# A change to a kernel

A Trainium2 kernel in raw Bass. Each change is traced through the code before it is run; then its result is given, and at the end why.

## The inputs

The reference program's inputs, by name, type and shape:

~~~text
x: float32 [3125, 128]
src: int32 [103125]
dst: int32 [103125]
edge_attr_16: float32 [103125, 16]
edge_weight: float32 [103125]
L0_gnn_W1: float32 [128, 128]
L0_gnn_b1: float32 [128]
L0_gnn_W2: float32 [128, 128]
L0_gnn_b2: float32 [128]
L0_gnn_eps: float32 []
L1_gnn_W1: float32 [128, 128]
L1_gnn_b1: float32 [128]
L1_gnn_W2: float32 [128, 128]
L1_gnn_b2: float32 [128]
L2_gnn_W1: float32 [128, 128]
L2_gnn_att_src1: float32 [8, 16]
L2_gnn_att_dst1: float32 [8, 16]
L2_gnn_b1: float32 [128]
L2_gnn_W2: float32 [128, 128]
L2_gnn_att_src2: float32 [1, 128]
L2_gnn_att_dst2: float32 [1, 128]
L2_gnn_b2: float32 [128]
L3_gnn_Ws: float32 [5, 128, 128]
L3_gnn_bs: float32 [5, 128]
L3_gnn_ews: float32 [5, 128, 16]
L3_gnn_ebs: float32 [5, 128]
~~~

## The kernel

This version passes the check below. Parts that the changes do not touch are left out, as marked.

~~~python
from contextlib import ExitStack, contextmanager
import concourse.bass as bass
from concourse import mybir
F32 = mybir.dt.float32
BF16 = mybir.dt.bfloat16
I16 = mybir.dt.int16
I32 = mybir.dt.int32
ALU = mybir.AluOpType
ACT = mybir.ActivationFunctionType
AX_X = mybir.AxisListType.X
P = 128
N_NODES = 3125
N_EDGES = 103125
D = 128
FE = 16
TILES = -(-N_NODES // P)
NP = TILES * P
STRIP = 5
STRIPS = TILES // STRIP
CS = 3
SW = STRIP * P
BANK = 512
# ... lines 23 to 27 left out
PAIR = 2
RE = 1024
RP = 102
ROWS = RP * RE // ROW
ROW_TILES = -(-ROWS // P)
WD = 2
TW = P // WD
WINDOWS = TILES * TW
LIVE_WINDOWS = -(-N_NODES // WD)
KEYS = WD * TILES
BW = 8
QW = 4
QUADS = 5
HOTS = 3
EC = 36
# ... lines 43 to 48 stand in the diff
CW = CB * CBANKS
HEADS = 8
HC = D // HEADS
LAYERS = 5
# ... lines 53 to 60 left out
LIVE = N_NODES + 1
RISE = 2.0 ** 40
CHUNKS = ((0, 6), (6, 12), (12, 18), (18, TILES))
V_PARTS = tuple((lo, lo + PERIOD) for lo in range(0, TILES, PERIOD))
assert CW >= N_NODES and TILES % STRIP == 0 and RP * RE >= N_EDGES + SLOTS * ROW
assert E_SLAB - EC * P >= N_EDGES and E_SLAB > RP * RE
class Memory:
# ... lines 68 to 70 left out
    def sb(self, name, shape, dtype):
        return self.ctx.enter_context(self.nc.sbuf_tensor(f"{self.phase}_{name}", shape, dtype))
    def ps(self, name, shape, dtype=F32):
        return self.ctx.enter_context(self.nc.psum_tensor(f"{self.phase}_{name}", shape, dtype))
    def sem(self, name):
        self.sems.append(self.nc.alloc_semaphore(f"{self.phase}_{name}"))
        return self.sems[-1]
# ... lines 78 to 82 left out
class Chain:
    def __init__(self, eng, sem, before=0):
        self.eng, self.sem, self.n, self.before = eng, sem, 0, before
    def __call__(self, ins):
        self.n += 1
        ins.then_inc(self.sem, 1)
        self.eng.wait_ge(self.sem, self.before + self.n)
# ... lines 90 to 103 left out
def halves(w):
    return [(0, BANK), (BANK, w)]
def edge_records(nc, a, k):
    with ExitStack() as ctx:
        m = Memory(nc, ctx, "rec")
        src, dst, after = (m.sb(n, [RP, RE], I32) for n in ("src", "dst", "after"))
        w, rest = m.sb("w", [RP, RE], F32), m.sb("rest", [RP, RE], F32)
# ... lines 111 to 116 left out
        one = m.sb("one", [1, 1], F32)
# ... lines 118 to 122 left out
        row = m.sb("row", [1, WINDOWS], F32)
# ... lines 124 to 126 left out
        pS = m.ps("pS", [TW, TILES])
        loaded, lasts, iotas, eps_in, stored = (m.sem(n) for n in ("loaded", "lasts", "iotas", "eps_in", "stored"))
        parts, weights, masks, tile_counted, flagged, turned, chain, row_out, scaled, gaps_done = (
            m.sem(n) for n in ("parts", "weights", "masks", "tile_counted", "flagged", "turned", "chain", "row_out",
                               "scaled", "gaps_done"))
# ... lines 132 to 134 left out
            def _(sp):
                sp.dma_start(last_i[:, :], a["row_last"]).then_inc(lasts, 16)
                for t, v in ((src, a["src"][0:RP * RE]), (dst, a["dst"][0:RP * RE]), (w, a["w"][0:RP * RE]),
                             (after, a["dst"][1:RP * RE + 1])):
                    sp.dma_start(t[:, :], v.rearrange("(p e) -> p e", e=RE)).then_inc(loaded, 16)
                sp.dma_start(eps[:, :], a["eps"].partition_broadcast(P)).then_inc(eps_in, 16)
                sp.wait_ge(parts, 2)
                sp.wait_ge(weights, 4)
                sp.dma_start(k.records.rearrange("(p r) f -> p r f", p=RP),
                             rec[:, :, :].rearrange("p (r e) f -> p r (e f)", e=ROW)).then_inc(stored, 16)
                sp.wait_ge(stored, 16)
# ... lines 146 to 162 left out
            def _(act):
                act.wait_ge(loaded, 64)
                nc.scalar.activation(rec[:, :, 3], w[:, :], ACT.Copy).then_inc(weights, 1)
                act.wait_ge(weights, 2)
                nc.scalar.activation(rec[:, :, 4], rest[:, :], ACT.Copy).then_inc(weights, 1)
                act.wait_ge(tile_counted, ROW_TILES)
                nc.scalar.activation(row[:, :].rearrange("p (b n) -> p b n", b=4), pC[:, :, 0:quarter],
                                     ACT.Copy).then_inc(row_out, 1)
# ... lines 171 to 272 left out
    shape = [P, n // PAIR, KEYS, PAIR]
# ... lines 274 to 279 left out
        ins = dve.tensor_tensor(key_hot[:, :, 1 + f], key_hot[:, :, 0], weight.broadcast_to(shape), ALU.mult)
# ... lines 281 to 285 left out
        ins = pe.matmul(out[:, KEYS:2 * KEYS], low_hot, key_hot[:, f, :], start=False, stop=f == PARTS,
                        skip_group_check=True)
# ... lines 288 to 302 left out
        slab_in, stored = ([m.sem(f"{n}{s}") for s in (0, 1)] for n in ("slab_in", "stored"))
        x_in, keyed, turned, tabs, hot0, hots, quads = (
            m.sem(n) for n in ("x_in", "keyed", "turned", "tabs", "hot0", "hots", "quads"))
# ... lines 306 to 324 left out
        def part_of(n, part):
            return (pw[:, n % QUADS, 0:QW * 2 * KEYS].rearrange("p (w f j) -> p w f j", w=QW, f=2)[:, :, part]
                    .rearrange("p w (t a) -> p a w t", t=WD))
        with nc.Block() as block:
            @block.sync
            def _(sp):
                sp.dma_start(k.x[:, :, :], a["x"].rearrange("(t p) f -> p t f", p=P)).then_inc(x_in, 16)
                for t in range(TILES):
                    sp.wait_ge(v_ready, t + 1)
                    sp.dma_start(k.vT[:, t * P:(t + 1) * P], v[:, t % 2, :]).then_inc(stored[t % 2], 16)
                for s in (0, 1):
                    sp.wait_ge(stored[s], 16 * len(range(s, TILES, 2)))
            @block.gpsimd
            def _(pool):
                for t in range(TILES):
                    if t > 1:
                        pool.wait_ge(turned, t - 1)
                    for j in range(SLOTS):
                        pool.indirect_dma_start(slab[:, t % 2, j * ROW:(j + 1) * ROW, :].rearrange("p e f -> p (e f)"),
                                                None, k.records,
                                                bass.IndirectOffsetOnAxis(ap=k.rows[:, t, j:j + 1], axis=0)
                                                ).then_inc(slab_in[t % 2], 16)
# ... lines 347 to 448 left out
        prev, v = m.sb("prev", [P, BW * WD], F32), m.sb("v", [P, BW * WD], F32)
# ... lines 450 to 452 left out
        moved, idx_ready, slab_in, gathered, keyed, turned, tabs, hot0, hots = (
            m.sem(n) for n in ("moved", "idx_ready", "slab_in", "gathered", "keyed", "turned", "tabs", "hot0", "hots"))
        taken, multiplied, weighted, summed, contracted, prev_in, v_ready, stored = (
            m.sem(n) for n in ("taken", "multiplied", "weighted", "summed", "contracted", "prev_in", "v_ready",
                               "stored"))
# ... lines 458 to 475 left out
        def part_of(part):
            return pw[:, :, part * KEYS:(part + 1) * KEYS].rearrange("p w (t a) -> p a w t", t=WD)
# ... lines 478 to 493 left out
                loops(sp, "sp", nothing, nothing, batch, nothing)
# ... lines 495 to 542 left out
            def _(act):
                def tile(p, t, i, n):
                    act.wait_ge(turned, i + 2)
                    act.wait_ge(hots, n + 1)
                    nc.scalar.activation(tab[:, :, :], pT[:, :, :], ACT.Copy).then_inc(tabs, 1)
                def batch(t, b, i, n):
                    act.wait_ge(multiplied, n + 2)
                    act.wait_ge(contracted, n + 1)
                    nc.scalar.activation(wt[:, :, :, :], part_of(1), ACT.Copy).then_inc(weighted, 1)
                loops(act, "act", nothing, tile, batch, nothing)
# ... lines 553 to 579 left out
def flat(ap):
    return ap.rearrange("p t f -> p (t f)")
# ... lines 582 to 597 left out
        y, sq, out, rest = (m.sb(n, [P, STRIP, D], F32) for n in ("y", "sq", "out", "rest"))
# ... lines 599 to 605 left out
        chain, normed, stored, split = (m.sem(n) for n in ("chain", "normed", "stored", "split"))
# ... lines 607 to 632 left out
            def _(pool):
                for i in range(STRIPS):
                    pool.wait_ge(normed, i + 1)
                    split_strip(pool, split, out, rest, parts, i)
# ... lines 637 to 691 left out
def split_strip(pool, done, x, rest, parts, i):
    link = Chain(pool, done, i * SPLIT_STEPS)
    at = slice(i * STRIP, (i + 1) * STRIP)
    link(pool.tensor_copy(parts[:, 0, at, :], x[:, :, :]))
    link(pool.tensor_tensor(rest[:, :, :], x[:, :, :], parts[:, 0, at, :], ALU.subtract))
    link(pool.tensor_copy(parts[:, 1, at, :], rest[:, :, :]))
    link(pool.tensor_tensor(parts[:, 2, at, :], rest[:, :, :], parts[:, 1, at, :], ALU.subtract))
    assert link.n == SPLIT_STEPS
def aggregate_strip(pe, pA, k, parts, i, features_ready=None, edge_terms=None):
# ... lines 701 to 712 stand in the diff
                                    .rearrange("p a n -> p (a n)"),
                                    start=False, stop=False, skip_group_check=True)
    if edge_terms:
        edge_terms()
    return pe.matmul(pA[:, 0:1], k.zeros[:, 0:P], k.zeros[:, 0:1], start=False, stop=True,
                     skip_group_check=True)
def mean_layer(nc, a, k, parts):
    with ExitStack() as ctx:
        m = Memory(nc, ctx, "mean")
        wT = m.sb("wT", [P, 2, D], F32)
        b1, b2 = m.sb("b1", [P, 1], F32), m.sb("b2", [P, D], F32)
# ... lines 724 to 731 stand in the diff
        places = m.sb("places", [P, P, EG], BF16)
        feat, left = m.sb("feat", [P, 2, EB, FE], F32), m.sb("left", [P, 2, EB, FE], F32)
# ... lines 734 to 743 stand in the diff
        turned, cs_ready, cs_used, agg_out, deg_out = (
            m.sem(n) for n in ("turned", "cs_ready", "cs_used", "agg_out", "deg_out"))
# ... lines 746 to 752 stand in the diff
        half = SW // 2
        FIRST, HIDDEN, SECOND, ROOT = 2, 4, 6, 10
        FINISH, LOAD, STORE = 6, 12, 20
        HB = EC // EB
# ... lines 757 to 759 left out
        def part_of(n, part):
            return eparts[:, n % 2, :, 1 + FE * part:1 + FE * (part + 1)]
        with nc.Block() as block:
            @block.sync
            def _(sp):
                def edges(t):
                    return sp.value_load(k.bases[0:1, t:t + 1], min_val=0, max_val=E_SLAB - EC * P)
                def load_dst(t):
                    if t > 1:
                        sp.wait_ge(hots, (t - 1) * HB)
                    sp.dma_start(dst[:, t % 2, :], a["dst"][bass.ds(edges(t), EC * P)]
                                 .rearrange("(p c) -> p c", c=EC)).then_inc(dst_in[t % 2], 16)
                def load_batch(n):
# ... lines 773 to 776 left out
                        sp.wait_ge(lower, n - 1)
# ... lines 778 to 786 stand in the diff
                for j in (0, 1):
                    sp.dma_start(w[:, j, :], a[f"w{j + 1}_1"]).then_inc(consts, 16)
                with nc.allow_non_contiguous_dma(reason="one value per partition"):
# ... lines 790 to 793 left out
                sp.dma_start(x[:, :, :], strip_of(k.x1, 0)).then_inc(loaded, 16)
# ... lines 795 to 811 stand in the diff
                    link = Chain(dve, deg_out, i * 2)
# ... lines 813 to 819 left out
                    dve.tensor_tensor(aggT[:, :], aggT[:, :], rdeg[:, :], ALU.mult).then_inc(aggT_ready, 1)
# ... lines 821 to 837 left out
                def match(n):
                    t, b = divmod(n, HB)
                    if b == 0:
                        dve.wait_ge(dst_in[t % 2], 16 * (t // 2 + 1))
                        dve.tensor_scalar(key[:, t % 2, 0:EC], dst[:, t % 2, :], float(t * P), None,
                                          ALU.subtract).then_inc(keyed, 1)
                        dve.wait_ge(keyed, t + 1)
                    if n > 1:
                        dve.wait_ge(chunks, n - 1)
                    shape = [P, (EB + 1) // EG, P, EG]
                    of = key[:, t % 2, b * EB:(b + 1) * EB + 1].rearrange("p (g c) -> p g c", c=EG)
                    dve.tensor_tensor(hot[:, n % 2], places[:, :, :].unsqueeze(1).broadcast_to(shape),
# ... lines 850 to 860 stand in the diff
                dve.wait_ge(made, 3)
                match(0)
                dve.wait_ge(w_turned, 1)
                dve.tensor_copy(wT[:, :, :], flatB[:, 0:2 * D].rearrange("p (j f) -> p j f", j=2)).then_inc(w_ready, 1)
# ... lines 865 to 934 left out
            def _(pe):
# ... lines 936 to 947 left out
                def add(n):
# ... lines 949 to 954 left out
                    for part in (0, 1, 2, None):
                        for h in (0, 1):
                            stat = ones[:, :] if part is None else parts[:, part, t, :]
                            ins = pe.matmul((pD if part is None else pA)[:, h, 0:half], stat,
                                            cs[:, n % CS, h * half:(h + 1) * half],
                                            start=t == 0 and part in (0, None), stop=t == TILES - 1 and part in (2, None),
                                            skip_group_check=True)
                    ins.then_inc(cs_used, 1)
                def batch(n):
                    t, b = divmod(n, HB)
                    pe.wait_ge(hots, n + 1)
                    pe.wait_ge(low, n + 1)
# ... lines 967 to 973 stand in the diff
                def first(i):
# ... lines 975 to 1002 left out
def rest_of_sums(nc, a, k):
    with ExitStack() as ctx:
        m = Memory(nc, ctx, "rsum")
        feat, left = m.sb("feat", [P, EB, FE], F32), m.sb("left", [P, EB, FE], F32)
        dst, key = m.sb("dst", [P, EB], I32), m.sb("key", [P, EB], F32)
        tile_at = m.sb("tile_at", [P, TILES], F32)
# ... lines 1009 to 1021 stand in the diff
            with eng.Fori(0, eng.value_load(k.passes[0:1, 8:9], min_val=1, max_val=ROWS // 128 + 2)) as p:
                before(p)
                with eng.Fori(0, eng.value_load(k.passes[0:1, 10:11], min_val=1, max_val=TILES)) as t:
                    with eng.Fori(0, eng.value_load(k.passes[0:1, 11:12], min_val=1, max_val=EC // EB)) as b:
                        body(t, b, eng.snap(done))
                        eng.reg_add(done, done, 1)
        def nothing(p):
            pass
# ... lines 1030 to 1056 stand in the diff
                          allow_small_or_imprecise_dtypes=True)
                pool.iota(iota[:, :], [[1, P]], base=0, channel_multiplier=0,
# ... lines 1059 to 1073 stand in the diff
                    for step, (to, ins) in enumerate((
                            (f[0], (feat, None)), (left[:, :, :], (feat, f[0])),
                            (f[1], (left, None)), (f[2], (left, f[1])))):
                        if step:
                            dve.wait_ge(part, n * (STEPS - 1) + (step + 1))
                            dve.nop(nofuse=True)
                        if ins[1] is None:
                            dve.tensor_copy(to, ins[0][:, :, :]).then_inc(part, 1)
                        else:
                            dve.tensor_tensor(to, ins[0][:, :, :], ins[1], ALU.subtract).then_inc(part, 1)
                    dve.wait_ge(keyed, n + 1)
                    dve.nop(nofuse=True)
                    for c in range(EB):
                        ins = dve.tensor_scalar(hot[:, c, :], iota[:, :], key[:, c:c + 1], None, ALU.is_equal)
# ... lines 1088 to 1097 stand in the diff
                    pe.wait_ge(hots, n + 1)
# ... lines 1099 to 1112 stand in the diff
        m = Memory(nc, ctx, f"lin{g.n}")
        w = m.sb("w", [P, D], F32)
# ... lines 1115 to 1120 left out
        consts, ones_set, turned, xT_ready, xh, tab_ready, terms, chain = (
            m.sem(n) for n in ("consts", "ones_set", "turned", "xT_ready", "xh", "tab_ready", "terms", "chain"))
        loaded, stored = ([m.sem(f"{n}{s}") for s in (0, 1)] for n in ("loaded", "stored"))
# ... lines 1124 to 1205 left out
        rows = m.sb("rows", [TILES, len(shares), heads, P], F32)
        pT = m.ps("pT", [TILES, len(shares), 2 * BANK])
        turned, ready, stored = m.sem("turned"), m.sem("ready"), m.sem("stored")
        with nc.Block() as block:
            @block.tensor
            def _(pe):
                with on_path(pe, k, path):
                    for i, (j, _) in enumerate(shares):
                        by_head = g.att[:, j, :].rearrange("p (t h) -> p h t", h=heads)
                        for h in range(heads):
                            ins = pe.transpose(pT[:, i, h * P:(h + 1) * P], by_head[:, h, :], k.ident[:, :])
                    ins.then_inc(turned, 1)
            @block.scalar
            def _(act):
                with on_path(act, k, path):
                    act.wait_ge(turned, 1)
                    for i in range(len(shares)):
                        nc.scalar.activation(rows[:, i, :, :].rearrange("t h p -> t (h p)"),
                                             pT[:, i, 0:heads * P], ACT.Copy).then_inc(ready, 1)
            @block.sync
            def _(sp):
                with on_path(sp, k, path):
                    for i, (_, dram) in enumerate(shares):
                        sp.wait_ge(ready, i + 1)
                        sp.dma_start(dram.rearrange("h (t p) -> t h p", p=P), rows[:, i, :, :]).then_inc(stored, 16)
                    sp.wait_ge(stored, 16 * len(shares))
# ... lines 1232 to 1235 left out
        row = m.sb("row", [P, NP], F32)
# ... lines 1237 to 1239 left out
        one = m.sb("one", [P, 1], F32)
        bias_set, loaded, far_ready, far_used, kept = (
            m.sem(n) for n in ("bias_set", "loaded", "far_ready", "far_used", "kept"))
        with nc.Block() as block:
            @block.sync
            def _(sp):
                with on_path(sp, k, True):
                    with sp.Fori(0, heads) as h:
                        sp.wait_ge(far_used, h * TILES + 1)
                        sp.dma_start(row[:, :], g.src_rows[bass.ds(h, 1), :].rearrange("a n -> (a n)")
                                     .partition_broadcast(P)).then_inc(loaded, 16)
# ... lines 1251 to 1315 left out
        chain, ends_ready, turned, end_ready, spread = (
            m.sem(n) for n in ("chain", "ends_ready", "turned", "end_ready", "spread"))
# ... lines 1318 to 1335 left out
            def _(pe):
                pe.wait_ge(ends_ready, 1)
                for j in (0, 1):
                    ins = pe.transpose(pT[:, j, :], ends[:, j:j + 1], k.ident[:, :])
                ins.then_inc(turned, 1)
                pe.wait_ge(end_ready, 1)
                pe.matmul(pB[:, :], ones[:, :], end[:, 0:1], start=True, stop=True).then_inc(spread, 1)
# ... lines 1343 to 1346 left out
        identb = m.sb("identb", [P, P], BF16)
        made, turned, upper, lower = m.sem("made"), m.sem("turned"), m.sem("upper"), m.sem("lower")
# ... lines 1349 to 1433 left out
        sums = m.sb("sums", [P, STRIP, w1], F32)
        acc = m.ps("acc", [P, 2, 2 * BANK])
        tab_in, stored = m.sem("tab_in"), m.sem("stored")
        shares_in = [[m.sem(f"shares_in{s}{x}") for x in (0, 1)] for s in (0, 1)]
        exps, larger, weights, steps_done, acc_ready, acc_out = (
            m.sem(n) for n in ("exps", "larger", "weights", "steps_done", "acc_ready", "acc_out"))
# ... lines 1440 to 1548 left out
        row = m.sb("row", [P, NP], F32)
        e = m.sb("e", [P, SLOTS, SW], F32)
        near, far = m.sb("near", [P, TILES], F32), m.sb("far", [P, TILES], F32)
        sums = m.sb("sums", [P, 2, STRIP, w1], F32)
        acc = m.ps("acc", [P, 2, 2 * BANK])
        tab_in, row_in = ([m.sem(f"{n}{i}") for i in range(STRIPS)] for n in ("tab_in", "row_in"))
        stored = [m.sem(f"stored{x}") for x in (0, 1)]
        near_ready, far_ready, exps, weights, steps_done, acc_out = (
            m.sem(n) for n in ("near_ready", "far_ready", "exps", "weights", "steps_done", "acc_out"))
# ... lines 1558 to 1590 left out
            def _(act):
                nc.scalar.activation(near[:, :], g.att[:, 0, :], ACT.Exp, bias=k.top[:, 2:3]).then_inc(near_ready, 1)
                act.wait_ge(far_ready, 1)
                for j in range(STRIPS):
                    act.wait_ge(row_in[j], 16)
                    def step(n, s, slot):
                        act.wait_ge(steps_done, n + 1)
                        act.nop(nofuse=True)
                        nc.scalar.activation(e[:, slot, :], row[:, j * SW:(j + 1) * SW], ACT.Exp,
                                             bias=far[:, bass.ds(s, 1)]).then_inc(exps, 1)
                    each_step(act, step, j)
# ... lines 1602 to 1648 left out
    PER_BANK = BANK // (2 * half)
    groups = range(TILES // PER_BANK)
# ... lines 1651 to 1655 left out
        row = m.sb("row", [P, LIVE], F32)
        mask = m.sb("mask", [P, MASKS, LIVE], BF16)
        v = m.sb("v", [P, TILES, 3, 3, w1], BF16)
        rest = m.sb("rest", [P, V_PARTS[0][1], 2, w1], F32)
# ... lines 1660 to 1662 left out
        row_in, tab_in, stored = [m.sem(f"row_in{x}") for x in range(len(CHUNKS))], m.sem("tab_in"), m.sem("stored")
# ... lines 1664 to 1855 left out
def gat_nodes(nc, a, k, g, parts):
    heads, hc, first = g.heads, D // g.heads, g.n == 1
    with ExitStack() as ctx:
        m = Memory(nc, ctx, f"post{g.n}")
        b = m.sb("b", [P, D], F32)
        y, sq, rest = (m.sb(n, [P, STRIP, D], F32) for n in ("y", "sq", "rest"))
        x, out = (m.sb(n, [P, 2, STRIP, D], F32) for n in ("x", "out"))
        sums = m.sb("sums", [P, 2, heads, STRIP, hc + 1], F32)
# ... lines 1864 to 1867 left out
        x_in, sums_in, stored = ([m.sem(f"{n}{s}") for s in (0, 1)] for n in ("x_in", "sums_in", "stored"))
        with nc.Block() as block:
# ... lines 1870 to 1891 left out
                def _(pool):
                    for i in range(STRIPS):
                        pool.wait_ge(normed, i + 1)
                        split_strip(pool, split, out[:, i % 2], rest, parts, i)
            @block.scalar
            def _(act):
                for i in range(STRIPS):
                    act.wait_ge(to_act, i + 1)
                    if first:
                        nc.scalar.activation(sq[:, :, :], sq[:, :, :], ACT.Exp).then_inc(from_act, 1)
                    else:
                        nc.scalar.activation(st[:, 2, :], st[:, 1, :], ACT.Sqrt).then_inc(from_act, 1)
            @block.vector
            def _(dve):
                links = 3 if first else 3 + NORM_LINKS
                dve.wait_ge(consts, 16)
                for i in range(STRIPS):
# ... lines 1909 to 1938 left out
                    else:
                        normalize(link, act_link, dve, y[:, :, :], sq[:, :, :], st, out[:, i % 2]).then_inc(normed, 1)
                    assert link.n == links, link.n
def sage_layers(nc, a, k, out_dram, first_parts):
# ... lines 1943 to 1965 stand in the diff
        def layers(eng, fn):
            with eng.Fori(0, LAYERS // 2) as u:
# ... lines 1968 to 1981 stand in the diff
                    sp.dma_start(b[:, par, :], a["bs"][at].rearrange("a d -> (a d)").partition_broadcast(P)
# ... lines 1983 to 1992 stand in the diff
                layers(sp, one)
# ... lines 1994 to 2018 stand in the diff
                        def features_ready(s):
                            if i == 0:
# ... lines 2021 to 2043 stand in the diff
                def one(l, par, is_last):
                    def split(i):
                        it = l * STRIPS + i
# ... lines 2047 to 2050 left out
                        act.wait_ge(y_ready, it + 2)
                        nc.scalar.activation(parts[1 - par][:, 0, i * STRIP:(i + 1) * STRIP, :], y[:, :, :],
                                             ACT.Relu).then_inc(high, 1)
                        act.wait_ge(rest, it + 1)
                        nc.scalar.activation(parts[1 - par][:, 1, i * STRIP:(i + 1) * STRIP, :], y[:, :, :],
# ... lines 2056 to 2062 stand in the diff
                            split(i - 1)
                    split(STRIPS - 1)
                layers(act, one)
            @block.vector
            def _(dve):
                links = 1 + NORM_LINKS
                def one(l, par, is_last):
                    for i in range(STRIPS):
                        it = l * STRIPS + i
                        dve.wait_ge(lin, it + 2)
# ... lines 2073 to 2081 left out
                        if is_last:
# ... lines 2083 to 2091 left out
                            normalize(link, act_link, dve, y[:, :, :], sq, st, out).then_inc(normed, 1)
                            assert link.n == links, link.n
                            continue
                        dve.wait_ge(high, it + 1)
                        dve.scalar_tensor_tensor(out=y[:, :, :], in0=y[:, :, :], scalar=0.0,
                                                 in1=parts[1 - par][:, 0, i * STRIP:(i + 1) * STRIP, :],
                                                 op0=ALU.max, op1=ALU.subtract).then_inc(rest, 1)
                        dve.wait_ge(middle, it + 1)
                        dve.tensor_tensor(parts[1 - par][:, 2, i * STRIP:(i + 1) * STRIP, :], y[:, :, :],
                                          parts[1 - par][:, 1, i * STRIP:(i + 1) * STRIP, :],
# ... lines 2102 to 2109 stand in the diff
        pass
    g = G()
    g.n, g.heads, g.x, g.out = n, heads, x_dram, out_dram
    g.table = nc.dram_tensor(f"table{n}", [heads, P, TILES, D // heads + 1], F32).ap()
    g.sums = nc.dram_tensor(f"att_sums{n}", [heads, P, TILES, D // heads + 1], F32).ap()
# ... lines 2115 to 2117 left out
    g.dst_rows = [nc.dram_tensor(f"dst_rows{n}{x}", [heads, NP], F32).ap() for x in (0, 1)]
# ... lines 2119 to 2137 left out
def program(nc, a, out):
    class K:
        pass
    k = K()
    with ExitStack() as ctx:
# ... lines 2143 to 2149 stand in the diff
        k.rdeg = m.sb("rdeg", [P, TILES], F32)
        k.wide = m.sb("wide", [1, 1], I32)
        k.top = m.sb("top", [P, 4], F32)
        k.made = m.sem("made")
        k.C = m.sb("C", [P, TILES, NP], BF16)
        with ExitStack() as lists:
            ml = Memory(nc, lists, "l")
            k.passes = ml.sb("passes", [1, 12], I32)
            k.bases = ml.sb("bases", [1, TILES], I32)
            with ExitStack() as edge:
# ... lines 2160 to 2163 left out
                k.rows = me.sb("rows", [TW, TILES, SLOTS], I32)
                k.own = me.sb("own", [P, P], F32)
                k.identb = me.sb("identb", [P, P], BF16)
                edge_records(nc, a, k)
# ... lines 2168 to 2173 stand in the diff
                mean_layer(nc, a, k, parts)
            rest_of_sums(nc, a, k)
# ... lines 2176 to 2210 left out
~~~

## The check

Each version is built for the chip and then run in the instruction-level simulator with its race detector on. The run must end, and the outputs must be finite and agree with the reference within bounds. A version can fail by a data race, a semaphore race, a deadlock, NaN or inf, wrong values, a read of memory that it has not written, or a refusal by the build. The simulator fills memory that was never written with NaN and refuses most reads of bytes that still belong to an earlier tile. The race detector takes semaphore waits and drains, with what follows from them, as order. Queue order serves between TensorE's matmuls and transposes, except in the row-tile case below; on another engine it does not order a compute instruction's write after an earlier compute instruction's read, whatever the distance. It also counts as data races, when nothing orders them, two engines on one PSUM bank and 32-partition quadrant, reads included; two matmuls from different row tiles of one tiling mode into one bank and quadrant; and two Pool instructions in which different Q7 cores both read or both write the same 16 partitions, the cores being counted from each operand's start partition. A wait on an engine's compute instruction covers its earlier compute instructions. Most reads of SBUF or PSUM bytes last written under another tensor's name are refused, padding included.

## Change 1, to the kernel above

~~~diff
--- before.py
+++ after.py
@@ -43,6 +43,8 @@
 EB = 9
 EG = 2
 ER = 3 * FE + 1
+E1 = FE + 1
+ES = 2 * 3 * E1
 E_SLAB = 24 * EC * P
 CB = 448
 CBANKS = 7
@@ -701,12 +703,13 @@
     for lo, _ in halves(SW):
         pe.matmul(pA[:, lo:lo + 1], k.zeros[:, 0:P], k.zeros[:, 0:1], start=True, stop=False,
                   skip_group_check=True)
+    live = min(SW, N_NODES - i * SW)
     with pe.Fori(0, STRIPS) as s:
         if features_ready:
             features_ready(s)
         for t in range(STRIP):
             for part in range(3):
-                for lo, hi in halves(SW):
+                for lo, hi in halves(live):
                     ins = pe.matmul(pA[:, lo:hi],
                                     parts[:, part, bass.ds(s * STRIP + t, 1), :].rearrange("p a f -> p (a f)"),
                                     k.C[:, bass.ds(s * STRIP + t, 1), bass.ds(i * SW + lo, hi - lo)]
@@ -724,8 +727,8 @@
         ones = m.sb("ones", [P, P], BF16)
         identb = m.sb("identb", [P, P], BF16)
         cs = m.sb("cs", [P, CS, SW], BF16)
-        x, y, sq, out = (m.sb(n, [P, STRIP, D], F32) for n in ("x", "y", "sq", "out"))
-        w = sq[:, 0:2, :]
+        x, y, out = (m.sb(n, [P, STRIP, D], F32) for n in ("x", "y", "out"))
+        sq, w = out, out[:, 0:2, :]
         aggT, hT = m.sb("aggT", [P, SW], F32), m.sb("hT", [P, SW], F32)
         rdeg = hT
         st = m.sb("st", [P, 3, STRIP], F32)
@@ -734,10 +737,8 @@
         dst, key = m.sb("dst", [P, 2, EC], I32), m.sb("key", [P, 2, EC + 1], BF16)
         eparts = m.sb("eparts", [P, 2, EB, ER], BF16)
         hot = m.sb("hot", [P, 2, (EB + 1) // EG, P, EG], BF16)
-        sums = m.sb("sums", [ER, P], F32)
-        loops = m.sb("loops", [ER, 1], F32)
         pT = m.ps("pT", [P, 2 * BANK], BF16)
-        pE = m.ps("pE", [ER, P])
+        pE = m.ps("pE", [P, ER])
         pA, pD, pB = (m.ps(n, [P, 2, BANK]) for n in ("pA", "pD", "pB"))
         flatB = pB.rearrange("p b n -> p (b n)")
         consts, loaded, w_turned, w_ready, made = (m.sem(n) for n in ("consts", "loaded", "w_turned", "w_ready", "made"))
@@ -746,7 +747,6 @@
         aggT_ready, p1, hT_ready, p2, added = (m.sem(n) for n in ("aggT_ready", "p1", "hT_ready", "p2", "added"))
         chain, var, std, normed, stored = (m.sem(n) for n in ("chain", "var", "std", "normed", "stored"))
         feat_in, dst_in = ([m.sem(f"{n}{s}") for s in (0, 1)] for n in ("feat_in", "dst_in"))
-        sums_stored = m.sem("sums_stored")
         high, lower, middle, low = (m.sem(n) for n in ("high", "lower", "middle", "low"))
         keyed, hots, chunks, sums_out = (m.sem(n) for n in ("keyed", "hots", "chunks", "sums_out"))
         steps = [(i, t) for i in range(STRIPS) for t in range(TILES)]
@@ -778,9 +778,6 @@
                     sp.dma_start(feat[:, n % 2], a["edge_attr"][bass.ds(edges(t), EC * P), :]
                                  .rearrange("(p c) f -> p c f", c=EC)[:, b * EB:(b + 1) * EB, :]
                                  ).then_inc(feat_in[n % 2], 16)
-                def store_sums(t):
-                    sp.wait_ge(sums_out, t + 1)
-                    sp.dma_start(k.edgeT[:, t * P:(t + 1) * P], sums[:, :]).then_inc(sums_stored, 16)
                 def store_strip(i):
                     sp.wait_ge(normed, i + 1)
                     sp.dma_start(strip_of(k.x2, i), out[:, :, :]).then_inc(stored, 16)
@@ -795,17 +792,13 @@
                 for n, (i, t) in enumerate(with_batch):
                     if n + 2 < len(with_batch):
                         load_batch(n + 2)
-                    if n % HB == 2 and n > HB:
-                        store_sums(n // HB - 1)
                     if t == LOAD and i:
                         sp.wait_ge(added, i)
                         sp.dma_start(x[:, :, :], strip_of(k.x1, i)).then_inc(loaded, 16)
                     if t == STORE and i:
                         store_strip(i - 1)
-                store_sums(TILES - 1)
                 store_strip(STRIPS - 1)
                 sp.wait_ge(stored, 16 * STRIPS)
-                sp.wait_ge(sums_stored, 16 * TILES)
             @block.vector
             def _(dve):
                 def mean(i):
@@ -850,11 +843,10 @@
                                       of.unsqueeze(2).broadcast_to(shape), ALU.is_equal).then_inc(hots, 1)
                 def finish_sums(t):
                     dve.wait_ge(chunks, (t + 1) * HB)
-                    if t:
-                        dve.wait_ge(sums_stored, 16 * t)
-                    dve.tensor_scalar(sums[:, :], pE[:, :], loops[:, :], None, ALU.add).then_inc(sums_out, 1)
+                    dve.tensor_scalar(k.esum[:, t, 0:1], pE[:, 0:1], 1.0, None, ALU.add)
+                    dve.tensor_reduce(k.esum[:, t, 1:E1], pE[:, 1:ER].rearrange("p (j f) -> p f j", j=3), AX_X,
+                                      ALU.add).then_inc(sums_out, 1)
                 dve.tensor_copy(identb[:, :], k.ident[:, :]).then_inc(made, 1)
-                dve.tensor_copy(loops[:, :], k.ident[0:ER, 0:1])
                 dve.memset(eparts[:, :, :, 0:1], 1.0)
                 dve.memset(key[:, :, EC:EC + 1], 0.0)
                 dve.memset(ones[:, :], 1.0).then_inc(made, 1)
@@ -967,7 +959,7 @@
                     if t and b == 0:
                         pe.wait_ge(sums_out, t)
                     for c in range(EB):
-                        ins = pe.matmul(pE[:, :], eparts[:, n % 2, c, :], hot[:, n % 2, c // EG, :, c % EG],
+                        ins = pe.matmul(pE[:, :], hot[:, n % 2, c // EG, :, c % EG], eparts[:, n % 2, c, :],
                                         start=b == 0 and c == 0, stop=b == HB - 1 and c == EB - 1,
                                         skip_group_check=True)
                     ins.then_inc(chunks, 1)
@@ -1009,13 +1001,24 @@
         iota = m.sb("iota", [P, P], BF16)
         eparts = m.sb("eparts", [P, EB, ER], BF16)
         hot = m.sb("hot", [P, EB, P], BF16)
-        prev, sums = m.sb("prev", [ER, P], F32), m.sb("sums", [ER, P], F32)
-        row, one = m.sb("row", [1, NP], F32), m.sb("one", [1, 1], F32)
-        pE, pD = m.ps("pE", [ER, P]), m.ps("pD", [P, TILES])
-        made, moved, loaded, keyed, part, hots, chunks, summed, stored, row_in, turned = (
-            m.sem(n) for n in ("made", "moved", "loaded", "keyed", "part", "hots", "chunks", "summed", "stored",
-                               "row_in", "turned"))
+        more = m.sb("more", [P, E1], F32)
+        ew = m.sb("ew", [P, LAYERS, E1], F32)
+        erest, wrest = m.sb("erest", [P, TILES, E1], F32), m.sb("wrest", [P, LAYERS, E1], F32)
+        estack = m.sb("estack", [P, TILES, 2, 3, E1], BF16)
+        wstack = m.sb("wstack", [P, LAYERS, 3, 3, E1], BF16)
+        identb = m.sb("identb", [P, P], BF16)
+        eT = m.sb("eT", [ES, NP], BF16)
+        wT, wT2 = m.sb("wT", [ES, LAYERS, D], BF16), m.sb("wT2", [ES // 2, LAYERS, D], BF16)
+        pE = m.ps("pE", [P, ER])
+        pS = m.ps("pS", [ES, 4, 2 * BANK], BF16)
+        pW, pW2 = m.ps("pW", [ES, 2 * BANK], BF16), m.ps("pW2", [ES // 2, 2 * BANK], BF16)
+        made, moved, loaded, keyed, part, hots, chunks, got, summed = (
+            m.sem(n) for n in ("made", "moved", "loaded", "keyed", "part", "hots", "chunks", "got", "summed"))
+        ew_in, e_parts, w_parts, e_turned, w_turned, e_out, w_out, stored = (
+            m.sem(n) for n in ("ew_in", "e_parts", "w_parts", "e_turned", "w_turned", "e_out", "w_out", "stored"))
         STEPS = 5
+        PER_BANK = 2 * BANK // P
+        groups = [(lo, min(TILES, lo + PER_BANK)) for lo in range(0, TILES, PER_BANK)]
         def loops(eng, name, before, body):
             done = eng.alloc_register(f"rsum_done_{name}")
             eng.reg_mov(done, 0)
@@ -1030,27 +1033,29 @@
         with nc.Block() as block:
             @block.sync
             def _(sp):
-                sp.sem_inc(stored, 16)
+                sp.sem_inc(summed, 1)
+                with nc.allow_non_contiguous_dma(reason="rows of 64 bytes"):
+                    sp.dma_start(ew[:, :, 0], a["ebs"].rearrange("l d -> d l")).then_inc(ew_in, 16)
+                    sp.dma_start(ew[:, :, 1:E1], a["ews"].rearrange("l d f -> d l f")).then_inc(ew_in, 16)
                 def before(p):
                     sp.wait_ge(moved, p + 1)
                     sp.nop(nofuse=True)
                 def body(t, b, n):
-                    sp.wait_ge(stored, n * 16 + 16)
+                    sp.wait_ge(summed, n + 1)
                     sp.nop(nofuse=True)
                     at = sp.value_load(k.bases[0:1, bass.ds(t, 1)], min_val=0, max_val=E_SLAB - EC * P)
                     sp.dma_start(feat[:, :, :], a["edge_attr"][bass.ds(at, EC * P), :]
                                  .rearrange("(p c) f -> p c f", c=EC)[:, bass.ds(b * EB, EB), :]).then_inc(loaded, 16)
                     sp.dma_start(dst[:, :], a["dst"][bass.ds(at, EC * P)]
                                  .rearrange("(p c) -> p c", c=EC)[:, bass.ds(b * EB, EB)]).then_inc(loaded, 16)
-                    sp.dma_start(prev[:, :], k.edgeT[:, bass.ds(t * P, P)]).then_inc(loaded, 16)
-                    sp.wait_ge(summed, n + 1)
-                    sp.nop(nofuse=True)
-                    sp.dma_start(k.edgeT[:, bass.ds(t * P, P)], sums[:, :]).then_inc(stored, 16)
-                    sp.wait_ge(stored, n * 16 + 32)
-                    sp.nop(nofuse=True)
                 loops(sp, "sp", before, body)
-                sp.dma_start(row[:, :], k.edgeT[0:1, :]).then_inc(row_in, 16)
-                sp.wait_ge(row_in, 16)
+                for i, (lo, hi) in enumerate(groups):
+                    sp.wait_ge(e_out, i + 1)
+                    sp.dma_start(k.edgeT[:, lo * P:hi * P], eT[:, lo * P:hi * P]).then_inc(stored, 16)
+                sp.wait_ge(w_out, 2)
+                sp.dma_start(k.ewT, wT[:, :, :]).then_inc(stored, 16)
+                sp.dma_start(k.ewT2, wT2[:, :, :]).then_inc(stored, 16)
+                sp.wait_ge(stored, 16 * (len(groups) + 2))
             @block.gpsimd
             def _(pool):
                 pool.iota(tile_at[:, :], [[P, TILES]], base=0, channel_multiplier=0,
@@ -1059,15 +1064,15 @@
                           allow_small_or_imprecise_dtypes=True).then_inc(made, 1)
             @block.vector
             def _(dve):
-                dve.memset(one[:, :], 1.0)
+                dve.tensor_copy(identb[:, :], k.ident[:, :]).then_inc(made, 1)
                 dve.memset(eparts[:, :, 0:1], 1.0).then_inc(part, 1)
-                dve.wait_ge(made, 1)
+                dve.wait_ge(made, 2)
                 def before(p):
                     dve.tensor_scalar(k.bases[:, :], k.bases[:, :], float(EC * P), float(E_SLAB - EC * P), ALU.add,
                                       ALU.min).then_inc(moved, 1)
                 def body(t, b, n):
                     f = [eparts[:, :, 1 + FE * j:1 + FE * (j + 1)] for j in range(3)]
-                    dve.wait_ge(loaded, n * 48 + 48)
+                    dve.wait_ge(loaded, n * 32 + 32)
                     dve.nop(nofuse=True)
                     dve.tensor_scalar(key[:, :], dst[:, :], tile_at[:, bass.ds(t, 1)], None,
                                       ALU.subtract).then_inc(keyed, 1)
@@ -1088,10 +1093,39 @@
                     ins.then_inc(hots, 1)
                     dve.wait_ge(chunks, n + 1)
                     dve.nop(nofuse=True)
-                    dve.tensor_tensor(sums[:, :], pE[:, :], prev[:, :], ALU.add).then_inc(summed, 1)
+                    dve.tensor_copy(more[:, 0:1], pE[:, 0:1])
+                    dve.tensor_reduce(more[:, 1:E1], pE[:, 1:ER].rearrange("p (j f) -> p f j", j=3), AX_X,
+                                      ALU.add).then_inc(got, 1)
+                    dve.wait_ge(got, n + 1)
+                    dve.nop(nofuse=True)
+                    of = k.esum[:, bass.ds(t, 1), :].rearrange("p a f -> p (a f)")
+                    dve.tensor_tensor(of, of, more[:, :], ALU.add).then_inc(summed, 1)
+                    dve.wait_ge(summed, n + 2)
+                    dve.nop(nofuse=True)
                 loops(dve, "dve", before, body)
-                dve.wait_ge(turned, 1)
-                dve.reciprocal(k.rdeg[:, :], pD[:, :])
+                dve.reciprocal(k.rdeg[:, :], k.esum[:, :, 0])
+                def in_parts(sem, x, rest, part_of, times):
+                    link = Chain(dve, sem)
+                    twice = x.unsqueeze(2).broadcast_to([P, x.shape[1], times, E1])
+                    rest_twice = rest.unsqueeze(2).broadcast_to([P, x.shape[1], times, E1])
+                    link(dve.tensor_copy(part_of(0), twice))
+                    link(dve.tensor_tensor(rest, x, part_of(0)[:, :, 0, :], ALU.subtract))
+                    link(dve.tensor_copy(part_of(1), rest_twice))
+                    link(dve.tensor_tensor(part_of(2), rest_twice, part_of(1), ALU.subtract))
+                in_parts(e_parts, k.esum[:, :, :], erest[:, :, :], lambda j: estack[:, :, :, j, :], 2)
+                dve.wait_ge(ew_in, 32)
+                in_parts(w_parts, ew[:, :, :], wrest[:, :, :], lambda j: wstack[:, :, j, :, :], 3)
+            @block.scalar
+            def _(act):
+                for i, (lo, hi) in enumerate(groups):
+                    act.wait_ge(e_turned, i + 1)
+                    nc.scalar.activation(eT[:, lo * P:hi * P], pS[:, i, 0:(hi - lo) * P], ACT.Copy).then_inc(e_out, 1)
+                act.wait_ge(w_turned, 1)
+                nc.scalar.activation(wT[:, :, :], pW[:, 0:LAYERS * D].rearrange("p (l d) -> p l d", d=D),
+                                     ACT.Copy).then_inc(w_out, 1)
+                act.wait_ge(w_turned, 2)
+                nc.scalar.activation(wT2[:, :, :], pW2[:, 0:LAYERS * D].rearrange("p (l d) -> p l d", d=D),
+                                     ACT.Copy).then_inc(w_out, 1)
             @block.tensor
             def _(pe):
                 def body(t, b, n):
@@ -1099,14 +1133,22 @@
                     pe.wait_ge(part, n * (STEPS - 1) + STEPS)
                     pe.nop(nofuse=True)
                     for c in range(EB):
-                        ins = pe.matmul(pE[:, :], eparts[:, c, :], hot[:, c, :], start=c == 0, stop=c == EB - 1)
+                        ins = pe.matmul(pE[:, :], hot[:, c, :], eparts[:, c, :], start=c == 0, stop=c == EB - 1)
                     ins.then_inc(chunks, 1)
                 loops(pe, "pe", nothing, body)
-                pe.wait_ge(row_in, 16)
-                pe.nop(nofuse=True)
-                for t in range(TILES):
-                    ins = pe.matmul(pD[:, t:t + 1], row[0:1, t * P:(t + 1) * P], one[:, :], start=True, stop=True)
-                ins.then_inc(turned, 1)
+                pe.wait_ge(made, 2)
+                pe.wait_ge(e_parts, 4)
+                for i, (lo, hi) in enumerate(groups):
+                    for t in range(lo, hi):
+                        ins = pe.transpose(pS[:, i, (t - lo) * P:(t - lo + 1) * P],
+                                           estack[:, t].rearrange("p w j f -> p (w j f)"), identb[:, :])
+                    ins.then_inc(e_turned, 1)
+                pe.wait_ge(w_parts, 4)
+                for to, j0, j1 in ((pW, 0, 2), (pW2, 2, 3)):
+                    for l in range(LAYERS):
+                        ins = pe.transpose(to[:, l * D:(l + 1) * D],
+                                           wstack[:, l, j0:j1].rearrange("p j w f -> p (j w f)"), identb[:, :])
+                    ins.then_inc(w_turned, 1)
 def gat_linear(nc, a, k, g):
     heads, hc = g.heads, D // g.heads
     with ExitStack() as ctx:
@@ -1943,23 +1985,19 @@
     with ExitStack() as ctx:
         m = Memory(nc, ctx, "sage")
         parts = [first_parts, m.sb("parts", [P, 3, TILES, D], BF16)]
-        ewT_all = m.sb("ewT_all", [ER, LAYERS, D], F32)
-        ewT = m.sb("ewT", [ER, 2, D], F32)
+        ewT, ewT2 = m.sb("ewT", [ES, LAYERS, D], BF16), m.sb("ewT2", [ES // 2, LAYERS, D], BF16)
         w, b = m.sb("w", [P, 2, D], F32), m.sb("b", [P, 2, D], F32)
-        edges = m.sb("edges", [ER, SW], F32)
+        edges = m.sb("edges", [ES, 2, SW], BF16)
         aggT = m.sb("aggT", [P, SW], F32)
         y = m.sb("y", [P, STRIP, D], F32)
-        ew = flat(y[:, :, :])[:, 0:LAYERS * ER].rearrange("p (l f) -> p l f", f=ER)
         st = m.sb("st", [P, 3, STRIP], F32)
         spare = parts[1].rearrange("p s t f -> p (s t f)").bitcast(F32)
         x, sq, out = (spare[:, n * SW:(n + 1) * SW].rearrange("p (t f) -> p t f", f=D) for n in range(3))
         pA = m.ps("pA", [P, 2, 2 * BANK])
         pO = m.ps("pO", [P, 2 * BANK])
-        pW = m.ps("pW", [ER, LAYERS, D])
-        loaded, ew_in, ew_turned, ew_ready, edges_in = (
-            m.sem(n) for n in ("loaded", "ew_in", "ew_turned", "ew_ready", "edges_in"))
+        loaded, ew_in = m.sem("loaded"), m.sem("ew_in")
+        edges_in = [m.sem(f"edges_in{x}") for x in (0, 1)]
         agg, aggT_ready, lin, y_ready = (m.sem(n) for n in ("agg", "aggT_ready", "lin", "y_ready"))
-        ew_slot = m.sem("ew_slot")
         high, rest, middle, low = (m.sem(n) for n in ("high", "rest", "middle", "low"))
         x_in, chain, var, std, normed, stored = (
             m.sem(n) for n in ("x_in", "chain", "var", "std", "normed", "stored"))
@@ -1968,14 +2006,17 @@
                 fn(u * 2, 0, False)
                 fn(u * 2 + 1, 1, False)
             fn(LAYERS - 1, 0, True)
+        def edge_slot(par, i):
+            return (par * STRIPS + i) % 2
+        def edge_count(l, par, i):
+            whole = (l - par) * STRIPS // 2 if isinstance(l, int) else None
+            ahead = (par * STRIPS + i) // 2 + 1
+            return (whole + ahead) * 16 if whole is not None else (l - par) * (STRIPS * 8) + ahead * 16
         with nc.Block() as block:
             @block.sync
             def _(sp):
-                with nc.allow_non_contiguous_dma(reason="rows of 64 bytes"):
-                    sp.dma_start(ew[:, :, 0], a["ebs"].rearrange("l d -> d l")).then_inc(ew_in, 16)
-                    for j in range(3):
-                        sp.dma_start(ew[:, :, 1 + FE * j:1 + FE * (j + 1)], a["ews"].rearrange("l d f -> d l f")
-                                     ).then_inc(ew_in, 16)
+                sp.dma_start(ewT[:, :, :], k.ewT).then_inc(ew_in, 16)
+                sp.dma_start(ewT2[:, :, :], k.ewT2).then_inc(ew_in, 16)
                 def one(l, par, is_last):
                     at = bass.ds(l, 1)
                     sp.dma_start(w[:, par, :], a["Ws"][at].rearrange("a f d -> (a f) d")).then_inc(loaded, 16)
@@ -1983,10 +2024,13 @@
                                  ).then_inc(loaded, 16)
                     for i in range(STRIPS):
                         sp.wait_ge(agg, l * STRIPS + (i + 1))
-                        sp.dma_start(edges[:, :], k.edgeT[:, i * SW:(i + 1) * SW]).then_inc(edges_in, 16)
+                        x01 = edge_slot(par, i)
+                        sp.dma_start(edges[:, x01, :], k.edgeT[:, i * SW:(i + 1) * SW]).then_inc(edges_in[x01], 16)
                         if is_last:
                             if i:
                                 sp.wait_ge(normed, i)
+                            else:
+                                sp.wait_ge(agg, l * STRIPS + 2)
                             sp.dma_start(x, strip_of(k.x3, i)).then_inc(x_in, 16)
                             if i:
                                 sp.dma_start(strip_of(out_dram, i - 1), out).then_inc(stored, 16)
@@ -1994,25 +2038,19 @@
                 sp.wait_ge(normed, STRIPS)
                 sp.dma_start(strip_of(out_dram, STRIPS - 1), out).then_inc(stored, 16)
                 sp.wait_ge(stored, 16 * STRIPS)
-            @block.gpsimd
-            def _(pool):
-                pool.wait_ge(ew_ready, 1)
-                for l in range(LAYERS):
-                    if l > 1:
-                        pool.wait_ge(agg, (l - 1) * STRIPS + 1)
-                    pool.tensor_copy(ewT[:, l % 2, :], ewT_all[:, l, :]).then_inc(ew_slot, 1)
             @block.tensor
             def _(pe):
                 def linear(l, par, i):
                     it = l * STRIPS + i
                     pe.wait_ge(aggT_ready, it + 1)
                     pe.wait_ge(y_ready, it + 1)
+                    if i == 0:
+                        pe.wait_ge(loaded, l * 32 + 32)
                     for c in range(STRIP):
                         ins = pe.matmul(pO[:, c * P:(c + 1) * P], aggT[:, c * P:(c + 1) * P], w[:, par, :],
                                         start=True, stop=True)
                     ins.then_inc(lin, 1)
                 def one(l, par, is_last):
-                    pe.wait_ge(loaded, l * 32 + 32)
                     for i in range(STRIPS):
                         if i > 1:
                             pe.wait_ge(aggT_ready, l * STRIPS + (i - 1))
@@ -2021,23 +2059,22 @@
                                 pe.wait_ge(low, l * STRIPS + s + 1)
                                 pe.nop(nofuse=True)
                         def edge_terms():
-                            if i == 0:
-                                pe.wait_ge(ew_slot, l + 1)
-                            pe.wait_ge(edges_in, (l * STRIPS + i) * 16 + 16)
-                            for lo, hi in halves(SW):
-                                pe.matmul(pA[:, i % 2, lo:hi], ewT[:, par, :], edges[:, lo:hi],
-                                          start=False, stop=False, skip_group_check=True)
+                            at = edges[:, edge_slot(par, i), :]
+                            pe.wait_ge(ew_in, 32)
+                            pe.wait_ge(edges_in[edge_slot(par, i)], edge_count(l, par, i))
+                            pe.nop(nofuse=True)
+                            for of, rows in ((ewT, ES), (ewT2, ES // 2)):
+                                weights = of[:, bass.ds(l, 1), :].rearrange("p a d -> p (a d)")
+                                for lo, hi in halves(SW):
+                                    pe.matmul(pA[:, i % 2, lo:hi], weights, at[0:rows, lo:hi],
+                                              start=False, stop=False, skip_group_check=True)
                         aggregate_strip(pe, pA[:, i % 2], k, parts[par], i, features_ready,
                                         edge_terms).then_inc(agg, 1)
                         if i:
                             linear(l, par, i - 1)
                     linear(l, par, STRIPS - 1)
-                pe.sem_inc(agg, 1)
+                pe.sem_inc(agg, 2)
                 pe.sem_inc(lin, 1)
-                pe.wait_ge(ew_in, 64)
-                for l in range(LAYERS):
-                    ins = pe.transpose(pW[:, l, :], ew[:, l, :], k.ident[:, :])
-                ins.then_inc(ew_turned, 1)
                 layers(pe, one)
             @block.scalar
             def _(act):
@@ -2056,7 +2093,7 @@
                                              ACT.Copy).then_inc(middle, 1)
                     for i in range(STRIPS):
                         it = l * STRIPS + i
-                        act.wait_ge(agg, it + 2)
+                        act.wait_ge(agg, it + 3)
                         act.wait_ge(lin, it + 1)
                         nc.scalar.activation(aggT[:, :], pA[:, i % 2, 0:SW], ACT.Copy).then_inc(aggT_ready, 1)
                         if i:
@@ -2102,8 +2139,6 @@
                                           ALU.subtract).then_inc(low, 1)
                 dve.sem_inc(low, STRIPS)
                 dve.sem_inc(y_ready, 1)
-                dve.wait_ge(ew_turned, 1)
-                dve.tensor_copy(ewT_all[:, :, :], pW[:, :, :]).then_inc(ew_ready, 1)
                 layers(dve, one)
 def attention_sums(nc, a, k, n, heads, x_dram, out_dram):
     class G:
@@ -2143,7 +2178,9 @@
         m = Memory(nc, ctx, "k")
         k.records = nc.dram_tensor("records", [ROWS, FIELDS * ROW], BF16).ap()
         k.vT = nc.dram_tensor("vT", [D, NP], F32).ap()
-        k.edgeT = nc.dram_tensor("edgeT", [ER, NP], F32).ap()
+        k.edgeT = nc.dram_tensor("edgeT", [ES, NP], BF16).ap()
+        k.ewT = nc.dram_tensor("ewT", [ES, LAYERS, D], BF16).ap()
+        k.ewT2 = nc.dram_tensor("ewT2", [ES // 2, LAYERS, D], BF16).ap()
         k.x1, k.x2, k.h, k.x3 = (nc.dram_tensor(n, [NP, D], F32).ap() for n in ("x1", "x2", "h", "x3"))
         k.ident = m.sb("ident", [P, P], F32)
         k.zeros = m.sb("zeros", [P, P], BF16)
@@ -2168,6 +2205,7 @@
                 k.x = me.sb("x", [P, TILES, D], F32)
                 sweep_counts(nc, a, k)
                 rest_of_counts(nc, a, k)
+            k.esum = ml.sb("esum", [P, TILES, E1], F32)
             with ExitStack() as layers_0_1:
                 parts = Memory(nc, layers_0_1, "x1").sb("parts", [P, 3, TILES, D], BF16)
                 gin_nodes(nc, a, k, parts)
~~~

### Trace

1. The diff, hunk by hunk.
 - Constants: `E1` = 17, `ES` = 102.
 - `aggregate_strip`: `live` narrows the feature matmuls' columns of `pA`.
 - `mean_layer`: `sq` and `w` become views of `out`; `sums`, `loops`, `sums_stored` and the `edgeT` stores go. `pE` becomes [128, 49] with matmul operands swapped; `finish_sums` writes `k.esum`.
 - `rest_of_sums`: `prev`, `row`, `pD` go; sums accumulate in `k.esum`. Three-way bf16 splits, transposes into `pS`/`pW`/`pW2` and ACT copies produce `edgeT`, `ewT`, `ewT2`.
 - `sage_layers`: weights load from DRAM; `edges` has two slots with two semaphores; `agg` starts at 2; the Pool block goes; the `loaded` wait moves.
 - `program`: new DRAM tensors and `k.esum`.

2. `live = min(SW, N_NODES - i * SW)`. Strips 0 to 3 give 640; strip 4 gives 3125 - 2560 = 565, so the halves are (0,512) and (512,565). Who writes columns 565..639? The opening `start=True` matmuls clear both banks' bits but write only columns 0 and 512. With `edge_terms`, the `ewT` matmul covers 512..639: bits clear in 565..639, so it overwrites there, and `ewT2` then adds. That agrees with the has_written rule on the Trainium skill's page "PSUM — Partial Sum Buffer".

3. A caller without `edge_terms`, presumably `gin_nodes`, would keep old data in those columns. Could it be unwritten? One strip needs two banks, so eight banks hold at most four buffers; the fifth strip reuses one that an earlier strip filled over all 640 columns. The data is finite and belongs to nodes 3125..3199. These rows were already non-zero after any bias, so the result depended on zero rows of `C` for them. The body of `gin_nodes` is left out, so the reading of its padded rows is not fully shown.

4. `mean_layer`: does `sq, w = out, out[:, 0:2, :]` collide? `w` is filled by DMA, transposed, and DVE passes `dve.wait_ge(w_turned, 1)` before `wT` is taken, so PE has finished reading before later DVE writes. The squares of strip i now write bytes that `store_strip(i-1)` reads. The wait on `stored` must stand before the squares, not merely before the last write. `normalize` takes no `stored` argument, so in the form used elsewhere a wait would stand ahead of the whole call; the exact lines (821 to 837) are left out. This remains the one access the print cannot close.

5. `finish_sums`. `hot.T @ eparts` gives [node, field], 128 by 49, in one bank. Column 0 is the count; `+ 1.0` replaces the unit that `loops` added to row 0. The reduce views columns 1..48 as f=16, j=3, writing [128,16] into `esum[:, t, 1:17]`. DVE waits `chunks >= (t+1)*4`; PE at tile t+1 waits `sums_out >= t+1`, raised on the reduce, which covers the earlier `tensor_scalar`. No same-bank overlap. The last tile waits `chunks >= 100`. Removing `sums_stored` removes both its waits and its increments; nothing waits on it now.

6. Space in the mean phase, bytes per partition: `C` 160000, `parts` 19200, program-level and list tensors about 1036, `esum` 1700. Locals: `cs` 3840, x/y/out 7680, aggT and hT 5120, st 60, places 512, feat and left 2304, dst and key 436, eparts 1764, hot 5120, wT 1024, biases 516, ones and identb 512: 28888. Total 210824 against about 212,800 usable; small padding fits. Before the change the locals had 3076 more and no 1700, so it shrinks. `rest_of_sums` runs after `parts` is released and takes about 23 KiB over 162736. PSUM there: pE 1, pS 4, pW 1, pW2 1, seven banks. In mean: 1+1+6 = 8. The `gin_nodes` total cannot be formed.

7. Loop in `rest_of_sums`. `summed` is preset to 1 by SP. Trip n=0: SP passes `>= 1`, issues two loads, `loaded` = 32; DVE waits 32. DVE finishes with `got >= 1`, the in-place add, then `summed >= 2`. SP's trip 1 needs 2, so `feat` and `dst` are free. The Trainium skill's "VectorE: DVE Perf Modes" says a DVE read after write needs a semaphore: `more` is guarded by `got`, `esum` by `summed`. PE trip n+1 waits `hots >= n+2`, raised after both `pE` reads. At pass change, DVE alters `bases` only after `summed`, hence after SP's value loads. `moved` guards the other direction.

8. Tail. `made` collects one increment each from DVE and Pool; waits ask for 2, needing both. No DVE/Pool cycle, since Pool waits for nothing. `in_parts` raises its semaphore four times, matching `pe.wait_ge(e_parts, 4)`. Shapes: [128,25,2,17] and [128,5,3,17], matching `twice`. Groups are (0,8),(8,16),(16,24),(24,25), one bank each; ACT reads bank i while PE writes bank i+1. Outputs are bf16, 128 contiguous even columns, matching their bf16 inputs. `eT` gets all 3200 columns before its stores; the final wait is 16*6 = 96 for four plus two stores.

9. Do stacked rows pair properly? Edge row order is (copy, part, f); weight row order is (part, copy, f). Row a*51+b*17+f multiplies weight part a by edge part b for a = 0,1. `ewT2` holds part 2 against `at[0:51]`, copy 0. All nine products appear. Column 0 is `ebs` times the count.

10. Sage slots. Global strip it = 5l+i uses slot it % 2; the count is 16*(it//2+1). At l=1, i=0: slot 1, 0+5//2+1 = 3 loads (it = 1,3,5): 48. At l=4, i=0: (10+1)*16 = 176, loads it = 0..20 even, 11. The register form's factor 40 equals 5*16/2. `agg` = 2 + strips done: SP at it=2 needs 3, so strip 0 has finished with slot 0. ACT's `it + 3` means strip `it` is done. The slot's next increment follows that completion, hence PE's wait.

11. Last layer: SP waits `agg >= 22`, twenty strips done, before `x` overwrites `parts[1]`; strip 19's edges were already issued, so no cycle. At i=1 its edges are issued before `normed >= 1`, which needs strip 1 aggregated. This closes.

12. Loading one strip earlier: could `w[:, par]` or `b[:, par]` be overwritten early? At layer l SP has passed `agg >= 5l`, 5l-2 strips done, strip 2 of layer l-1. PE order puts layer l-2's last linear before it, and `low` waits at that layer's strip 0 prove DVE finished layer l-2. Moving `loaded` before linear 0 still precedes the first use of `w`; DVE inherits it through `lin`. The next layer's increments follow strip 2 of this layer, after that wait.

13. `ewT2` uses 51 contraction rows, a 64-row tile at row 0, beside full-height matmuls in one bank. Those are not two row tiles of one mode, so the collision rule on row tiles does not name them.

14. Weighing: every printed wait, shape and byte balances. The riskiest new access is `sq` writing `out` while a store reads it, closed only if the unseen `stored` wait precedes `normalize`; the stale padding columns come second. The forecast is a pass.

Verdict before the run: it passes the check (chance of passing: 80 in 100).

### Result

The version passed the check. It also gave the right result on a Trainium2 chip.

## Why change 1 passed

A near version failed with a data race:

~~~text
RaceCondition: Single-core race (core 0)
WRITE(sage_parts) without proper synchronization with prior op READ(sage_parts) which is PE instruction #22129, but this WRITE is only synchronized with PE instructions through #22120. The current op is SDMA packets on HWDGE queue of SP (qSPDynamicHW) engines 0,1,2,3,4,5,6,7,8,9,10,11,12,13,14,15 (#354 on engine 0).
Prior Instruction I-43125 :  PE Matmult out=[dt.float32@sage_pA_set+512:[[2048, 128], [1, 53]]] in=[dt.bfloat16@k_C_set:R[PE_tmp_43123][[80000, 128], [1, 53]], dt.bfloat16@sage_parts_set:R[PE_tmp_43116][[9600, 128], [1, 128]]] start_tensor_calc=False stop_tensor_calc=False tile_size=(128, 128) tile_position=(0, 0) 
[cut]
~~~

From that version to this one:

~~~diff
--- before.py
+++ after.py
@@ -2030,4 +2030,6 @@
                             if i:
                                 sp.wait_ge(normed, i)
+                            else:
+                                sp.wait_ge(agg, l * STRIPS + 2)
                             sp.dma_start(x, strip_of(k.x3, i)).then_inc(x_in, 16)
                             if i:
~~~

The place that could break most easily is the start of the last layer. There `x` is a view of `parts[1]`, whose bytes layer 3 (par 1) reads through PE until its fifth strip ends.

The change preloads with `pe.sem_inc(agg, 2)` where the old code used 1, so that edge loads run one strip further ahead. At l = 4, i = 0 the ordinary `sp.wait_ge(agg, l * STRIPS + (i + 1))` asks for 21, which now proves only 19 strips done. Under the old preload it proved 20, and that protected the same `x` load.

The added `sp.wait_ge(agg, l * STRIPS + 2)` asks for 22, so strips 0 to 19 are finished before the DMA writes.

The near version lacks that `else`. Its message names an SP-queue DMA write of `sage_parts` against a PE matmul that reads it, ordered only through PE #22120 while the reader is #22129. The matmul's 53 columns at +512 match 565 - 512 in the short fifth strip, in buffer 0 as i = 4 gives. That is layer 3's last strip.

The deciding rule, from the check's statement, is that semaphore waits supply the order between engines. The counts come from the code. The version also gave the right result on the chip. The near version on a chip: not run.

The trace in hindsight. The forecast was right. Step 11 decided it: "SP waits `agg >= 22`, twenty strips done, before `x` overwrites `parts[1]`" is the line whose absence made the near version race. The counts in steps 10 and 12 that support it recount correctly. Step 8 has one false sentence: `eT` does not get all 3200 columns before its stores, since store i waits only for `e_out` to reach i + 1, which proves the columns of groups 0 to i. That is enough for the columns it reads, so the step's conclusion stands.

Step 3 guessed the caller ("presumably `gin_nodes`") and left its padded rows open; the only call of `aggregate_strip` stands in `sage_layers` and passes `edge_terms`. Step 4 rested on left-out lines for the `stored` wait. Step 6 could not total `gin_nodes`. The pass settles these for the simulator: no race on `out`, no refused read in the padding, and the build fits. Step 14 ranked the `sq` view above the `parts[1]` overlay, the place where the near version broke.

To carry over. When a semaphore's preload is raised so that one wait can run further ahead, recount every other wait on that semaphore, especially one that also guards reuse of a buffer, here the DMA into a view of `parts[1]`.
